# A change to a kernel

A Trainium2 kernel in raw Bass. Each change is traced through the code before it is run; then its result is given, and at the end why.

## The inputs

From the reference program:

~~~python
kernel_name = 'mk_seq_postln_d1_jaxref_r4_9f0d09'
~~~

The reference program's inputs, by name, type and shape:

~~~text
L0_attn_query: float32 [16, 512, 256]
L0_attn_wq: float32 [256, 256]
L0_attn_wk: float32 [256, 256]
L0_attn_wv: float32 [256, 256]
L0_attn_wo: float32 [256, 256]
L0_attn_Aq: float32 [256, 8]
L0_attn_Bq: float32 [8, 256]
L0_attn_Av: float32 [256, 8]
L0_attn_Bv: float32 [8, 256]
L0_ffn_W_exp: float32 [256, 1024]
L0_ffn_b_exp: float32 [1024]
L0_ffn_up_weights: float32 [10, 512, 2, 2]
L0_ffn_up_bias: float32 [1024]
L0_ffn_down_weights: float32 [10, 512, 2, 2]
L0_ffn_W_con: float32 [1024, 256]
L0_ffn_b_con: float32 [256]
L0_ffn_down_bias: float32 [256]
~~~

## The kernel

This version passes the check below. Parts that the changes do not touch are left out, as marked.

~~~python
import concourse.bass as bass
from concourse import mybir
from contextlib import ExitStack
FP32 = mybir.dt.float32
BF16 = mybir.dt.bfloat16
ALU = mybir.AluOpType
ACT = mybir.ActivationFunctionType
AX = mybir.AxisListType
B, T, D = 16, 512, 256
H, DH = 16, 16
HID = 1024
P = 128
NT = T // P
KD = D // P
NHT = HID // P
GH = 4
NG = H // GH
UG = 5
NU = NG * UG
LEAD = 8
R = 8
NPART = 3
PRODUCTS = [(0, 0), (1, 0), (2, 0), (0, 1), (1, 1), (0, 2)]
NK = len(PRODUCTS) * DH
EPS = 1e-5
LORA = 4.0
SCALE = 0.25
STAGES_IN = 7
STAGES_X = 3
NPAIR = HID // 2
DMA = 16
def pos(tile):
    return (tile + NT - 1) % NT
def steps(i, static):
    out = []
    def put(kind, b, n=0, top=B):
        if not static or 0 <= b < top:
            out.append((kind, b, n))
    def setup(when, kind, n=0):
        if static and i == when:
            out.append((kind, 0, n))
    first = {0: ("QK", i + 1, 0), 1: ("QK", i + 1, 2), 2: ("QK", i + 1, 3),
             4: ("W2", i - 2, 0), 5: ("W2", i - 2, 1), 6: ("W2", i - 2, 2), 7: ("W2", i - 2, 3),
             10: ("V", i + 1, 0), 11: ("WO", i - 1, 0), 12: ("WO", i - 1, 1),
             15: ("XT", i - 1, 0), 16: ("W1", i - 1, 0), 17: ("W1", i - 1, 2),
             18: ("W1", i - 1, 4), 19: ("W1", i - 1, 6)}
    second = {3: ("MT", i, 1), 8: ("MT", i, 2), 13: ("MT", i, 3), 18: ("MT", i + 1, 0)}
    third = {0: ("QK", i + 1, 1), 13: ("V", i + 1, 1), 15: ("XT", i - 1, 1), 16: ("W1", i - 1, 1),
             17: ("W1", i - 1, 3), 18: ("W1", i - 1, 5), 19: ("W1", i - 1, 7)}
    for t in range(NU):
        g, u = t // UG, t % UG
# ... lines 52 to 83 left out
            put(*third[t])
        if t == 0:
            put("GE", i - 2)
        if t == 1:
            put("ROPE", i + 1, 0)
            put("SPLIT", i + 1, 0)
            put("QKW", i + 1, 0)
        if t == 2:
            put("ROPE", i + 1, 1)
        if t == 3:
            put("SPLIT", i + 1, 1)
            put("QKW", i + 1, 1)
        if t == 5:
            put("FILL", i + 1, 0)
        if t == 6:
            put("SMOC", i - 1, 1)
        if t == 7:
            put("RCP", i - 1, 1)
            put("REC", i - 1, 1)
            put("LNA", i - 2, 1)
        if t == 8:
            put("ON", i - 1, 1)
            put("LNB", i - 2, 1)
            put("OUT", i - 2)
        if t == 12:
# ... lines 109 to 116 left out
            put("RCP", i, 0)
            put("REC", i, 0)
        if t == 18:
            put("ON", i, 0)
        if t % 2 and t < 2 * STAGES_IN:
            setup(-1, "BU", t // 2)
        if t in (4, 8, 12, 16):
            setup(-1, "BD", t // 4 - 1)
        if t in (2, 5, 8):
            setup(0, "BD", 4 + t // 3)
        if 1 <= t <= NHT:
            setup(0, "UM", t - 1)
        if t == NHT + 1:
            setup(0, "ZL")
        if t >= NHT:
            setup(0, "XU", t - NHT)
        if t == 0:
            setup(1, "XB")
        if t < 12:
            setup(1, "XD", t)
        if 1 <= t <= 4:
            setup(1, "UT", t - 1)
        if t == 12:
            for n in range(2):
                setup(1, "DM", n)
        if t in (13, 14, 15):
            for n in range(2 * (t - 12), 2 * (t - 11)):
                setup(1, "DM", n)
    return out
PER = {"QK": 4, "V": 2, "MT": NG, "WO": 2, "XT": KD, "W1": NHT, "W2": NT, "UM": NHT, "UT": 4, "DM": NHT}
def layer(nc, xT_d, x_d, wqk_d, wv_d, aqT_d, bq_d, avT_d, bv_d, wo_d, wexpT_d, bexp_d, upin_d,
          upx_d, upbias_d, dnin_d, dnx_d, wcon_d, bcon_d, dbias_d, cos_d, sin_d, ident_d, mask_d,
          out_d):
    ctx = ExitStack()
    with ctx:
        def sb(name, shape, dt=FP32):
            return ctx.enter_context(nc.sbuf_tensor(name, shape, dt))
        def pb(name, shape, dt=FP32):
            return ctx.enter_context(nc.psum_tensor(name, shape, dt))
        def sem(name):
            return ctx.enter_context(nc.semaphore(name))
        q_st = sb("q_st", [P, H, T], BF16)
        k_st = sb("k_st", [P, H, T], BF16)
        pT = sb("pT", [P, 2, UG, 2 * T])
        xT = sb("xT", [P, KD, T])
        cosT = sb("cosT", [P, T])
        sinT = sb("sinT", [P, T])
        rope_in = sb("rope_in", [P, 2, 4, T])
        rot = sb("rot", [P, 2, T])
        parts = sb("parts", [P, 2, NPART, 2, T], BF16)
# ... lines 167 to 177 left out
        gact = sb("gact", [P, NHT, T])
# ... lines 179 to 183 left out
        wqk = sb("wqk", [P, KD, 4 * P])
        wv = sb("wv", [P, KD, D])
# ... lines 186 to 188 left out
        bias_out = sb("bias_out", [P, D])
        gbias = sb("gbias", [P, NHT])
# ... lines 191 to 195 left out
        ve = sb("ve", [P, 2, NT])
        rstd = sb("rstd", [P, 2, NT])
        mhalf = sb("mhalf", [P, NT])
        lora_a = sb("lora_a", [R, 2, D])
        lora_b = sb("lora_b", [R, 2, D])
        w_x = sb("w_x", [P, 2, STAGES_X, 4, 4])
        b_x = sb("b_x", [P, NHT])
        b_t = sb("b_t", [P, 2, 4])
        b_u = sb("b_u", [P, 2, 4])
        mask = sb("mask", [P, 2 * P])
        tmp_x = sb("tmp_x", [P, 2, D])
        ga = gact[:, :, :].rearrange("p a c -> p (a c)")
        mat = [[ga[:, (2 * k + j) * HID:(2 * k + j + 1) * HID] for j in range(2)]
               for k in range(2)]
        win = [w1[:, :, :].rearrange("p a c -> p (a c)"), w2[:, :, :].rearrange("p a c -> p (a c)")]
# ... lines 211 to 218 left out
        ps_m = pb("ps_m", [P, T])
        ps_mb = ps_m[:, :].bitcast(BF16)
        qk_scr = nc.dram_tensor("qk_scr", (B, 2, NPART * DH, H, T), BF16, kind="Internal").ap()
        o_scr = nc.dram_tensor("o_scr", (B, NG, P, T), FP32, kind="Internal").ap()
        m_scr = nc.dram_tensor("m_scr", (B, NG, NPART * GH, T), BF16, kind="Internal").ap()
        r_scr = nc.dram_tensor("r_scr", (B, 2, 8, T), FP32, kind="Internal").ap()
# ... lines 225 to 229 left out
        sm_in, oc_in, rcp_done, rec_out = sem("sm_in"), sem("oc_in"), sem("rcp_done"), sem("rec_out")
        rb_in, on_done = sem("rb_in"), sem("on_done")
        mrow_out, mrow_in = sem("mrow_out"), sem("mrow_in")
        done = {k: sem(f"{k}_done") for k in PER}
        evac = {k: sem(f"{k}_evac") for k in PER}
# ... lines 235 to 242 left out
        lnd = [sem("ln1_done"), sem("ln2_done")]
        x1b_done, gelu_done, out_sent = sem("x1b_done"), sem("gelu_done"), sem("out_sent")
        c_in, w_in, wx_in, c_ready = sem("c_in"), sem("w_in"), sem("wx_in"), sem("c_ready")
        lo_in, wz_in = sem("lora_in"), sem("w_con_in")
        lora_mm, lora_add = sem("lora_mm"), sem("lora_add")
        win_in = [sem("up_w_in"), sem("down_w_in")]
        bf = [sem("up_stage"), sem("down_stage")]
        bx = [sem("up_cross"), sem("down_cross")]
        bb = sem("bias_stage")
        pool_c = sem("pool_c")
        passed = {nc.sync: sem("sp_passed"), nc.vector: sem("dve_passed"), nc.gpsimd: sem("pool_passed")}
        FILLN = 9 * DMA
        N_WX = 9
        block = ctx.enter_context(nc.Block())
        def each(eng, one):
            for i in (-1, 0, 1, 2):
                for s in steps(i, True):
                    one(s)
            with eng.Fori(3, B - 1) as i:
                for s in steps(i, False):
                    one(s)
            for i in (B - 1, B, B + 1):
                for s in steps(i, True):
                    one(s)
        def wait(eng, s, value):
            if isinstance(value, int) and value <= 0:
                return
            eng.wait_ge(s, value)
        def hold(eng, s, value):
            if isinstance(value, int):
                wait(eng, s, value)
            else:
                eng.wait_ge(s, value)
                eng.sem_inc(passed[eng], 1)
        @block.sync
        def _(sp):
            sp.dma_start(lora_a[:, 0, :], aqT_d).then_inc(lo_in, DMA)
            sp.dma_start(lora_a[:, 1, :], avT_d).then_inc(lo_in, DMA)
            sp.dma_start(lora_b[:, 0, :], bq_d).then_inc(lo_in, DMA)
            sp.dma_start(lora_b[:, 1, :], bv_d).then_inc(lo_in, DMA)
            sp.dma_start(wqk[:, :, :], wqk_d.rearrange("(k p) c -> p k c", p=P)).then_inc(w_in, DMA)
            sp.dma_start(xT[:, :, :], xT_d[0, :, :].rearrange("(k p) t -> p k t", p=P))\
              .then_inc(xT_in, DMA)
            sp.dma_start(cosT[:, :], cos_d).then_inc(w_in, DMA)
            sp.dma_start(sinT[:, :], sin_d).then_inc(w_in, DMA)
            sp.dma_start(wv[:, :, :], wv_d.rearrange("(k p) c -> p k c", p=P)).then_inc(w_in, DMA)
            sp.dma_start(ident[:, :], ident_d).then_inc(c_in, DMA)
            sp.dma_start(mask[:, :], mask_d).then_inc(c_in, DMA)
            sp.dma_start(wo[:, :, :], wo_d.rearrange("(k p) c -> p k c", p=P)).then_inc(wx_in, DMA)
            sp.dma_start(w_x[:, 0, :, :, :], upx_d).then_inc(wx_in, DMA)
            sp.dma_start(w_x[:, 1, :, :, :], dnx_d).then_inc(wx_in, DMA)
            sp.dma_start(gbias[:, :], upbias_d).then_inc(wx_in, DMA)
            sp.dma_start(b_x[:, :], bexp_d).then_inc(wx_in, DMA)
            sp.dma_start(bias_out[:, :], bcon_d.partition_broadcast(P)).then_inc(wx_in, DMA)
            sp.dma_start(tmp_x[:, 0, :], dbias_d.partition_broadcast(P)).then_inc(wx_in, DMA)
            for k in range(2):
                sp.dma_start(half_up[k][:, :, :],
                             wexpT_d[k * NPAIR:(k + 1) * NPAIR, :].rearrange("(b p) c -> p b c", p=P))\
                  .then_inc(wx_in, DMA)
            def one(step):
                kind, b, n = step
# ... lines 304 to 342 left out
                elif kind == "SMOC":
                    hold(sp, raw_out, DMA * (NG * b + 2 * n + 2))
                    hold(sp, done["WO"], 2 * b)
                    hold(sp, rcp_done, 2 * b + n)
                    both = o_scr[b, 2 * n:2 * n + 2, :, :].rearrange("g (h r) t -> (g h) r t", h=GH)
                    sp.dma_start(s_m[:, :], both[:, DH, :].rearrange("h (c t) -> h c t", c=8))\
                      .then_inc(sm_in, DMA)
                    sp.dma_start(o_c[:, n, :], both[:, 0:DH, :]).then_inc(oc_in, DMA)
                elif kind == "REC":
                    hold(sp, rcp_done, 2 * b + n + 1)
                    sp.dma_start(r_scr[b, n, :, :].rearrange("h (c t) -> (h c) t", c=8), r_m[:, :])\
                      .then_inc(rec_out, DMA)
                    hold(sp, rec_out, DMA * (2 * b + n + 1))
                    hold(sp, on_done, 2 * b)
                    sp.dma_start(r_b[:, n, :],
                                 r_scr[b, n, :, :].unsqueeze(1).broadcast_to([8, DH, T]))\
# ... lines 359 to 364 left out
            sp.wait_ge(out_sent, DMA * B)
        @block.tensor
        def _(pe):
            pe.wait_ge(lo_in, 4 * DMA)
            for n in range(2 * KD):
                w, k = n // KD, n % KD
                if n:
                    pe.wait_ge(lora_add, n)
                pe.matmul(ps_m[:, 0:D], lora_a[:, w, k * P:(k + 1) * P], lora_b[:, w, :],
                          start=True, stop=True).then_inc(lora_mm, 1)
            pe.wait_ge(lora_add, 2 * KD)
            last = [None]
            def one(step):
# ... lines 378 to 401 left out
                    def s_mm(off, qt, k0, k1, start):
                        h = hd
                        return pe.matmul(ps_s[:, off:off + (k1 - k0)],
                                         q_st[0:NK, h, pos(qt) * P:(pos(qt) + 1) * P],
                                         k_st[0:NK, h, k0:k1], start=start, stop=False,
                                         skip_group_check=True)
                    def s_mask(o, cols):
                        m = maskb[:, 0:P] if cols == P else \
                            maskb[:, :].rearrange("p (a c) -> p a c", a=2)
                        return pe.matmul(o, identb[:, :], m, start=False, stop=True,
                                         skip_group_check=True)
                    def pairs(bank):
                        return ps_s[:, bank * T:(bank + 1) * T].rearrange("p (a c) -> p a c", a=2)
# ... lines 415 to 436 left out
                    def t_mm(off, h, kt, q0, q1, start):
                        return pe.matmul(dst[:, off:off + (q1 - q0)],
                                         k_st[0:NK + NPART, h, pos(kt) * P:(pos(kt) + 1) * P],
                                         q_st[0:NK + NPART, h, q0:q1], start=start, stop=True,
                                         skip_group_check=True)
# ... lines 442 to 503 left out
                elif kind == "UM":
                    if n == 0:
                        pe.wait_ge(bf[0], 6 * STAGES_IN + 1)
                        pe.wait_ge(wx_in, DMA * N_WX)
                    m_up = mat[0][STAGES_IN % 2][:, n * P:(n + 1) * P]
                    pe.matmul(ps_m[:, 0:D], m_up, tile_up[n], start=True, stop=True)
                    pe.matmul(ps_m[:, D:D + 1], m_up, b_x[:, n:n + 1], start=False, stop=True,
                              skip_group_check=True).then_inc(done["UM"], 1)
                elif kind == "UT":
                    if n == 0:
                        pe.wait_ge(bx[0], 12 * 4)
                    k, half = n // 2, n % 2
                    for t in range(4):
# ... lines 517 to 535 left out
                    one(s)
        @block.scalar
        def _(act):
            act.dma_start(win[0], upin_d[0, :].partition_broadcast(P)).then_inc(win_in[0], DMA)
            def one(step):
                kind, b, n = step
                if kind == "ST":
                    g, u = n // UG, n % UG
                    act.wait_ge(st_done, NU * b + n + 1)
                    if u == 0:
                        wait(act, pv_done, NG * b + g - 1)
                    act.activation(pT[:, g % 2, u, :], ps_t[:, n % 2, :], ACT.Exp, scale=SCALE)\
                       .then_inc(exp_done, 1)
                elif kind == "OE":
                    act.wait_ge(pv_done, NG * b + n + 1)
                    wait(act, raw_out, DMA * (NG * b + n))
                    act.activation(o_raw[:, :], ps_o[:, :], ACT.Copy).then_inc(o_evac, 1)
                elif kind == "V":
                    act.wait_ge(done["V"], 2 * b + n + 1)
                    wait(act, vcopy, b)
                    act.activation(v_new[:, 2 * n:2 * n + 2, :].rearrange("p a c -> p (a c)"),
                                   ps_m[:, :], ACT.Copy).then_inc(evac["V"], 1)
                elif kind == "VC":
                    wait(act, pv_done, NG * b)
                    act.wait_ge(evac["V"], 2 * b + 2)
                    act.wait_ge(pool_c, 1)
                    act.activation(v_aug[:, :, :, 0:DH],
                                   v_new[:, :, :].rearrange("p a (h d) -> p a h d", h=H), ACT.Copy)\
                       .then_inc(vcopy, 1)
                elif kind == "SPLIT":
                    act.wait_ge(rope_done, 2 * b + n + 1)
                    wait(act, qk_out, DMA * (2 * b - 1 + n))
                    act.activation(parts[:, n, 0, :, :], rot[:, :, :], ACT.Copy).then_inc(p1_done, 1)
                    act.wait_ge(r1_done, 2 * b + n + 1)
                    act.activation(parts[:, n, 1, :, :], rot[:, :, :], ACT.Copy).then_inc(p2_done, 1)
                elif kind == "XT":
                    act.wait_ge(done["XT"], 2 * b + n + 1)
                    wait(act, done["W1"], NHT * b)
                    act.activation(x1T[:, n, :], ps_m[:, :], ACT.Copy).then_inc(evac["XT"], 1)
                elif kind == "GE":
                    act.wait_ge(evac["W1"], NHT * (b + 1))
                    act.activation(gact[:, :, :], gact[:, :, :], ACT.Gelu).then_inc(gelu_done, 1)
                elif kind == "BU" and n + 1 < STAGES_IN:
                    act.wait_ge(bf[0], 6 * (n + 1))
                    act.dma_start(win[0], upin_d[n + 1, :].partition_broadcast(P))\
                       .then_inc(win_in[0], DMA)
            each(act, one)
        @block.vector
        def _(dve):
            dve.wait_ge(w_in, 4 * DMA)
            for n in range(2 * KD):
                dst = (wqk, wv)[n // KD][:, n % KD, 0:D]
                dve.wait_ge(lora_mm, n + 1)
                dve.scalar_tensor_tensor(out=dst, in0=ps_m[:, 0:D], scalar=LORA, in1=dst,
                                         op0=ALU.mult, op1=ALU.add).then_inc(lora_add, 1)
            dve.wait_ge(c_in, DMA * 2)
            dve.tensor_copy(identb[:, :], ident[:, :]).then_inc(c_ready, 1)
            dve.tensor_copy(maskb[:, :], mask[:, :]).then_inc(c_ready, 1)
            dve.memset(k_st[96:P, :, :], 1.0).then_inc(c_ready, 1)
            dve.tensor_copy(mat[0][0].rearrange("p (b c) -> p b c", b=NHT),
                            ident[:, :].unsqueeze(1).broadcast_to([P, NHT, P])).then_inc(bf[0], 1)
            def one(step):
                kind, b, n = step
                if kind == "S":
                    g, u = n // UG, n % UG
# ... lines 601 to 622 left out
                elif kind == "MT":
                    dve.wait_ge(done["MT"], NG * b + n + 1)
                    wait(dve, mrow_out, DMA * (NG * b + n))
                    dve.tensor_copy(m_row[:, :], ps_mb[0:NPART * GH, 0:T]).then_inc(evac["MT"], 1)
                elif kind == "QK":
                    dve.wait_ge(done["QK"], 4 * b + n + 1)
                    if n % 2 == 0:
                        wait(dve, rope_done, 2 * b + n // 2 - 1)
                    a, c = ((0, cosT), (1, sinT)) if n % 2 == 0 else ((2, sinT), (3, cosT))
                    dve.tensor_tensor(rope_in[:, n // 2, a[0], :], ps_m[:, :], a[1][:, :], ALU.mult)
                    dve.tensor_tensor(rope_in[:, n // 2, c[0], :], ps_m[:, :], c[1][:, :], ALU.mult)\
                       .then_inc(evac["QK"], 1)
                elif kind == "SPLIT":
                    dve.wait_ge(p1_done, 2 * b + n + 1)
                    dve.tensor_tensor(rot[:, :, :], rot[:, :, :], parts[:, n, 0, :, :], ALU.subtract)\
                       .then_inc(r1_done, 1)
                    dve.wait_ge(p2_done, 2 * b + n + 1)
                    dve.tensor_tensor(parts[:, n, 2, :, :], rot[:, :, :], parts[:, n, 1, :, :],
                                      ALU.subtract).then_inc(p3_done, 1)
                elif kind == "RCP":
                    dve.wait_ge(sm_in, DMA * (2 * b + n + 1))
                    wait(dve, rec_out, DMA * (2 * b + n))
                    dve.reciprocal(r_m[:, :], s_m[:, :]).then_inc(rcp_done, 1)
                elif kind == "WO":
                    dve.wait_ge(done["WO"], 2 * b + n + 1)
                    if n == 0:
                        dve.wait_ge(xres_in, DMA * (b + 1))
                        wait(dve, x1b_done, b)
                        wait(dve, done["XT"], 2 * b)
                    dve.tensor_tensor(x1[:, 2 * n:2 * n + 2, :].rearrange("p a c -> p (a c)"),
                                      ps_m[:, :],
                                      x_res[:, 2 * n:2 * n + 2, :].rearrange("p a c -> p (a c)"),
                                      ALU.add).then_inc(evac["WO"], 1)
                elif kind == "W1":
                    dve.wait_ge(done["W1"], NHT * b + n + 1)
                    if n == 0:
                        wait(dve, done["W2"], NT * b)
                    dve.tensor_scalar(gact[:, n, :], ps_m[:, :], gbias[:, n:n + 1], None, ALU.add)\
                       .then_inc(evac["W1"], 1)
                elif kind == "W2":
                    dve.wait_ge(done["W2"], NT * b + n + 1)
# ... lines 664 to 689 left out
                    butterfly_in(dve, 0, n, mat[0], win[0], win_in[0], bf[0], tmp_v)
                elif kind == "UM":
                    dve.wait_ge(done["UM"], n + 1)
                    dve.tensor_copy(b_x[:, n:n + 1], ps_m[:, D:D + 1]).then_inc(bb, 1)
                    dve.tensor_copy(tile_up[n], ps_m[:, 0:D]).then_inc(evac["UM"], 1)
                    if n == 0:
                        dve.tensor_tensor(bias_out[:, :], bias_out[:, :], tmp_x[:, 0, :], ALU.add)\
                           .then_inc(c_ready, 1)
                        dve.wait_ge(c_ready, 4)
                elif kind == "UT":
                    k, half = n // 2, n % 2
                    dve.wait_ge(done["UT"], n + 1)
                    dve.tensor_copy(w1[:, k, T * half:T * (half + 1)], ps_m[:, :]).then_inc(evac["UT"], 1)
                elif kind == "DM":
                    dve.wait_ge(done["DM"], n + 1)
                    dve.tensor_copy(w2[:, n, :], ps_m[:, 0:D]).then_inc(evac["DM"], 1)
# ... lines 706 to 713 left out
                elif kind == "XB":
                    dve.wait_ge(bb, NHT)
                    c = NHT
                    for st in range(STAGES_X):
                        pairs = b_x[:, :].rearrange("p (n x k) -> p n x k", x=2, k=2 ** st)
                        for half in range(2):
                            for x in range(2):
                                w = w_x[:, 0, st, 2 * half + x, :].rearrange("p (n k) -> p n k", k=2 ** st)
                                o = b_t[:, half, :] if x == 0 else b_u[:, half, :]
                                dve.tensor_tensor(o.rearrange("p (n k) -> p n k", k=2 ** st),
                                                  pairs[:, :, x, :], w, ALU.mult).then_inc(bb, 1)
                                c += 1
                        dve.wait_ge(bb, c)
                        for half in range(2):
                            dve.tensor_tensor(pairs[:, :, half, :],
                                              b_t[:, half, :].rearrange("p (n k) -> p n k", k=2 ** st),
                                              b_u[:, half, :].rearrange("p (n k) -> p n k", k=2 ** st),
                                              ALU.add).then_inc(bb, 1)
                            c += 1
                        dve.wait_ge(bb, c)
                    dve.tensor_tensor(gbias[:, :], gbias[:, :], b_x[:, :], ALU.add).then_inc(c_ready, 1)
                    dve.wait_ge(c_ready, 5)
            each(dve, one)
        @block.gpsimd
        def _(pool):
            pool.memset(mhalf[:, :], -0.5)
            pool.memset(v_aug[:, :, :, :], 1.0).then_inc(pool_c, 1)
            pool.dma_start(win[1], dnin_d[0, :].partition_broadcast(P)).then_inc(win_in[1], DMA)
            pool.wait_ge(c_in, DMA * 2)
            pool.tensor_copy(mat[1][0].rearrange("p (b c) -> p b c", b=NHT),
                             ident[:, :].unsqueeze(1).broadcast_to([P, NHT, P])).then_inc(bf[1], 1)
            def one(step):
                kind, b, n = step
                if kind == "ST":
                    g, u = n // UG, n % UG
                    hold(pool, exp_done, NU * b + n + 1)
                    if u < GH:
                        v = pT[:, g % 2, u, 3 * P:6 * P].rearrange("p (a c) -> p a c", a=3)
                    else:
                        v = pT[:, g % 2, u, :].rearrange("p (a c) -> p a c", a=GH)[:, :, 0:P]
                    pool.affine_select(out=v, in_=v, compare_op=ALU.is_ge, fill=0.0, base=0,
                                       pattern=[[0, 3 if u < GH else GH], [1, P]],
                                       channel_multiplier=-1).then_inc(mask_done, 1)
                elif kind == "ROPE":
                    pool.wait_ge(evac["QK"], 4 * b + 2 * n + 2)
                    wait(pool, p3_done, 2 * b + n)
                    pool.tensor_tensor(rot[:, 0, :], rope_in[:, n, 0, :], rope_in[:, n, 2, :], ALU.subtract)
                    pool.tensor_tensor(rot[:, 1, :], rope_in[:, n, 1, :], rope_in[:, n, 3, :], ALU.add)\
                        .then_inc(rope_done, 1)
                elif kind == "ON":
                    pool.wait_ge(rb_in, DMA * (2 * b + n + 1))
                    pool.wait_ge(oc_in, DMA * (2 * b + n + 1))
                    pool.tensor_tensor(o_c[:, n, :], o_c[:, n, :], r_b[:, n, :], ALU.mult)\
                        .then_inc(on_done, 1)
                elif kind == "LNA":
                    pool.wait_ge(ve1[n], b + 1)
                    pool.tensor_tensor(rstd[:, n, :], ve[:, n, :], mhalf[:, :], ALU.pow)\
                        .then_inc(pw1[n], 1)
                elif kind == "LNB" and n == 0:
                    pool.wait_ge(lnd[0], b + 1)
                    pool.wait_ge(c_ready, 4)
                    wait(pool, evac["W2"], NT * b)
                    pool.tensor_tensor(x1b[:, :, :], x1[:, :, :],
                                       bias_out[:, :].unsqueeze(1).broadcast_to([P, NT, D]), ALU.add)\
                        .then_inc(x1b_done, 1)
                elif kind == "BD":
                    butterfly_in(pool, 1, n, mat[1], win[1], win_in[1], bf[1], tmp_p)
                    if n + 1 < STAGES_IN:
                        pool.dma_start(win[1], dnin_d[n + 1, :].partition_broadcast(P))\
                            .then_inc(win_in[1], DMA)
            each(pool, one)
def butterfly_in(eng, which, s, mat, w, w_in, count, tmp):
    wv = w.rearrange("p (x k) -> p x k", x=4)
    t = tmp.rearrange("p (x k) -> p x k", x=2)
    size = 2 ** s if which == 0 else 2 ** (STAGES_IN - 1 - s)
    src = mat[s % 2].rearrange("p (n x k) -> p n x k", x=2, k=size)
    dst = mat[(s + 1) % 2].rearrange("p (n x k) -> p n x k", x=2, k=size)
    n = 1 + 6 * s
    eng.wait_ge(w_in, DMA * (s + 1))
    for half in range(2):
        eng.wait_ge(count, n)
        for x in range(2):
            eng.tensor_tensor(t[:, x, :].rearrange("p (n k) -> p n k", k=size), src[:, :, x, :],
                              wv[:, 2 * half + x, :].rearrange("p (n k) -> p n k", k=size),
                              ALU.mult).then_inc(count, 1)
            n += 1
        eng.wait_ge(count, n)
        eng.tensor_tensor(dst[:, :, half, :], t[:, 0, :].rearrange("p (n k) -> p n k", k=size),
                          t[:, 1, :].rearrange("p (n k) -> p n k", k=size), ALU.add).then_inc(count, 1)
        n += 1
    if which == 1:
        eng.wait_ge(count, n)
def cross(eng, tiles, w, st, p, tmp, count, n):
    size = 2 ** st
    a = (p // size) * 2 * size + p % size
    first, second = tiles[a], tiles[a + size]
    if n:
        eng.wait_ge(count, n)
    eng.tensor_scalar(tmp[:, 0, :], second, w[:, st, 1, p:p + 1], None, ALU.mult).then_inc(count, 1)
    eng.tensor_scalar(tmp[:, 1, :], first, w[:, st, 2, p:p + 1], None, ALU.mult).then_inc(count, 1)
    eng.wait_ge(count, n + 2)
    eng.scalar_tensor_tensor(out=first, in0=first, scalar=w[:, st, 0, p:p + 1], in1=tmp[:, 0, :],
                             op0=ALU.mult, op1=ALU.add).then_inc(count, 1)
    eng.scalar_tensor_tensor(out=second, in0=second, scalar=w[:, st, 3, p:p + 1], in1=tmp[:, 1, :],
                             op0=ALU.mult, op1=ALU.add).then_inc(count, 1)
def kernel(**inputs):
# ... lines 820 to 822 left out
    def inp(name):
        return np.asarray(inputs["L0_" + name])
# ... lines 825 to 831 left out
    eo = np.concatenate([even, even + 1])
    wqk = np.concatenate([inp("attn_wq")[:, eo], inp("attn_wk")[:, eo]], axis=1)
    def stage_weights(w, turned):
        w = w.reshape(w.shape[0], NPAIR, 4).transpose(0, 2, 1)
        return w[:, [0, 2, 1, 3]] if turned else w
    up, down = stage_weights(inp("ffn_up_weights"), False), stage_weights(inp("ffn_down_weights"), True)
    def across(w):
        return w[STAGES_IN:].reshape(STAGES_X, 4, 4, P).transpose(3, 0, 1, 2)
    i = np.arange(0, DH, 2, dtype=np.float32) / DH
    theta = order.astype(np.float32)[:, None] / np.float32(10000.0) ** i[None, :]
    theta = np.repeat(theta.T.astype(np.float64), H, axis=0)
    tri = np.where(np.arange(P)[None, :] > np.arange(P)[:, None], np.float32(-1e30), np.float32(0))
    arrays = {
        "xT": xT,
        "x": xp,
        "wqk": wqk,
        "wv": inp("attn_wv"),
        "aqT": inp("attn_Aq").T,
        "bq": inp("attn_Bq")[:, eo],
        "avT": inp("attn_Av").T,
        "bv": inp("attn_Bv"),
        "wo": inp("attn_wo"),
        "wexpT": inp("ffn_W_exp").T,
        "bexp": inp("ffn_b_exp").reshape(NHT, P).T,
        "upin": up[:STAGES_IN].reshape(STAGES_IN, 4 * NPAIR),
        "upx": across(up),
        "upbias": inp("ffn_up_bias").reshape(NHT, P).T,
        "dnin": down[STAGES_IN - 1::-1].reshape(STAGES_IN, 4 * NPAIR),
        "dnx": across(down),
        "wcon": inp("ffn_W_con"),
        "bcon": inp("ffn_b_con"),
        "dbias": inp("ffn_down_bias"),
        "cos": np.cos(theta).astype(np.float32),
        "sin": np.sin(theta).astype(np.float32),
        "ident": np.eye(P, dtype=np.float32),
        "mask": np.concatenate([tri, tri], axis=1),
    }
    nc = bacc.Bacc("TRN2", target_bir_lowering=False, num_devices=1)
    args = []
    for name in arrays:
        arrays[name] = np.ascontiguousarray(arrays[name])
        a = arrays[name]
        args.append(nc.dram_tensor(f"in_{name}", a.shape, mybir.dt.from_np(a.dtype), kind="ExternalInput").ap())
    args.append(nc.dram_tensor("out_0", (B, T, D), FP32, kind="ExternalOutput").ap())
# ... lines 876 to 880 left out
~~~

## The check

Each version is built for the chip and then run in the instruction-level simulator with its race detector on. The run must end, and the outputs must be finite and agree with the reference within bounds. A version can fail by a data race, a semaphore race, a deadlock, NaN or inf, wrong values, a read of memory that it has not written, or a refusal by the build. The simulator fills memory that was never written with NaN and refuses most reads of bytes that still belong to an earlier tile.

## Change 1, to the kernel above

~~~diff
--- before.py
+++ after.py
@@ -31,6 +31,16 @@
 DMA = 16
 def pos(tile):
     return (tile + NT - 1) % NT
+def spread(when, kind, first, per):
+    return [(when, first + k, kind, sum(per[:k]), c) for k, c in enumerate(per)]
+SETUP_UNITS = (
+    [(-1, 1, "BU", 0, 2), (-1, 6, "BU", 2, 3), (-1, 7, "BU", 5, 3)] +
+    [(0, t, "BU", 8 + t, 1) for t in range(6)] +
+    [(-1, 2, "BD", 0, 2), (-1, 6, "BD", 2, 2), (-1, 7, "BD", 4, 1)] +
+    [(0, t, "BD", 5 + t, 1) for t in range(9)] +
+    spread(0, "UM", 6, [1] * NHT) + [(0, 14, "ZL", 0, 1)] +
+    spread(0, "XU", 14, [2] * 6) + [(1, 0, "XB", 0, 1)] + spread(1, "UT", 1, [1] * 4) +
+    spread(1, "XD", 0, [1] * 12) + spread(1, "DM", 12, [2] * 4))
 def steps(i, static):
     out = []
     def put(kind, b, n=0, top=B):
@@ -43,9 +53,9 @@
              4: ("W2", i - 2, 0), 5: ("W2", i - 2, 1), 6: ("W2", i - 2, 2), 7: ("W2", i - 2, 3),
              10: ("V", i + 1, 0), 11: ("WO", i - 1, 0), 12: ("WO", i - 1, 1),
              15: ("XT", i - 1, 0), 16: ("W1", i - 1, 0), 17: ("W1", i - 1, 2),
-             18: ("W1", i - 1, 4), 19: ("W1", i - 1, 6)}
+             14: ("V", i + 1, 1), 18: ("W1", i - 1, 4), 19: ("W1", i - 1, 6)}
     second = {3: ("MT", i, 1), 8: ("MT", i, 2), 13: ("MT", i, 3), 18: ("MT", i + 1, 0)}
-    third = {0: ("QK", i + 1, 1), 13: ("V", i + 1, 1), 15: ("XT", i - 1, 1), 16: ("W1", i - 1, 1),
+    third = {0: ("QK", i + 1, 1), 15: ("XT", i - 1, 1), 16: ("W1", i - 1, 1),
              17: ("W1", i - 1, 3), 18: ("W1", i - 1, 5), 19: ("W1", i - 1, 7)}
     for t in range(NU):
         g, u = t // UG, t % UG
@@ -84,16 +94,17 @@
             put(*third[t])
         if t == 0:
             put("GE", i - 2)
-        if t == 1:
-            put("ROPE", i + 1, 0)
-            put("SPLIT", i + 1, 0)
-            put("QKW", i + 1, 0)
-        if t == 2:
-            put("ROPE", i + 1, 1)
-        if t == 3:
-            put("SPLIT", i + 1, 1)
-            put("QKW", i + 1, 1)
-        if t == 5:
+        for n in range(2):
+            if t == 3 * n + 1:
+                put("ROPE", i + 1, n)
+                put("PART0", i + 1, n)
+            if t == 3 * n + 2:
+                put("RES1", i + 1, n)
+                put("PART1", i + 1, n)
+            if t == 3 * n + 3:
+                put("PART2", i + 1, n)
+                put("QKW", i + 1, n)
+        if t == 7:
             put("FILL", i + 1, 0)
         if t == 6:
             put("SMOC", i - 1, 1)
@@ -102,6 +113,8 @@
             put("REC", i - 1, 1)
             put("LNA", i - 2, 1)
         if t == 8:
+            put("RB", i - 1, 1)
+        if t == 9:
             put("ON", i - 1, 1)
             put("LNB", i - 2, 1)
             put("OUT", i - 2)
@@ -117,36 +130,17 @@
             put("RCP", i, 0)
             put("REC", i, 0)
         if t == 18:
+            put("RB", i, 0)
+        if t == 19:
             put("ON", i, 0)
-        if t % 2 and t < 2 * STAGES_IN:
-            setup(-1, "BU", t // 2)
-        if t in (4, 8, 12, 16):
-            setup(-1, "BD", t // 4 - 1)
-        if t in (2, 5, 8):
-            setup(0, "BD", 4 + t // 3)
-        if 1 <= t <= NHT:
-            setup(0, "UM", t - 1)
-        if t == NHT + 1:
-            setup(0, "ZL")
-        if t >= NHT:
-            setup(0, "XU", t - NHT)
-        if t == 0:
-            setup(1, "XB")
-        if t < 12:
-            setup(1, "XD", t)
-        if 1 <= t <= 4:
-            setup(1, "UT", t - 1)
-        if t == 12:
-            for n in range(2):
-                setup(1, "DM", n)
-        if t in (13, 14, 15):
-            for n in range(2 * (t - 12), 2 * (t - 11)):
-                setup(1, "DM", n)
+        for when, at, kind, n, count in SETUP_UNITS:
+            if t == at:
+                for k in range(n, n + count):
+                    setup(when, kind, k)
     return out
 PER = {"QK": 4, "V": 2, "MT": NG, "WO": 2, "XT": KD, "W1": NHT, "W2": NT, "UM": NHT, "UT": 4, "DM": NHT}
-def layer(nc, xT_d, x_d, wqk_d, wv_d, aqT_d, bq_d, avT_d, bv_d, wo_d, wexpT_d, bexp_d, upin_d,
-          upx_d, upbias_d, dnin_d, dnx_d, wcon_d, bcon_d, dbias_d, cos_d, sin_d, ident_d, mask_d,
-          out_d):
+def layer(nc, xT_d, x_d, wqk_d, wv_d, lora_d, wo_d, wexpT_d, upin_d, dnin_d, wx_d, bx_d, wcon_d,
+          bout_d, cs_d, ident_d, mask_d, out_d):
     ctx = ExitStack()
     with ctx:
         def sb(name, shape, dt=FP32):
@@ -159,8 +153,7 @@
         k_st = sb("k_st", [P, H, T], BF16)
         pT = sb("pT", [P, 2, UG, 2 * T])
         xT = sb("xT", [P, KD, T])
-        cosT = sb("cosT", [P, T])
-        sinT = sb("sinT", [P, T])
+        cs = sb("cs", [P, 2, T])
         rope_in = sb("rope_in", [P, 2, 4, T])
         rot = sb("rot", [P, 2, T])
         parts = sb("parts", [P, 2, NPART, 2, T], BF16)
@@ -196,10 +189,9 @@
         ve = sb("ve", [P, 2, NT])
         rstd = sb("rstd", [P, 2, NT])
         mhalf = sb("mhalf", [P, NT])
-        lora_a = sb("lora_a", [R, 2, D])
-        lora_b = sb("lora_b", [R, 2, D])
+        lora = sb("lora", [R, 4, D])
         w_x = sb("w_x", [P, 2, STAGES_X, 4, 4])
-        b_x = sb("b_x", [P, NHT])
+        b_x = sb("b_x", [P, 2, NHT])
         b_t = sb("b_t", [P, 2, 4])
         b_u = sb("b_u", [P, 2, 4])
         mask = sb("mask", [P, 2 * P])
@@ -243,16 +235,16 @@
         lnd = [sem("ln1_done"), sem("ln2_done")]
         x1b_done, gelu_done, out_sent = sem("x1b_done"), sem("gelu_done"), sem("out_sent")
         c_in, w_in, wx_in, c_ready = sem("c_in"), sem("w_in"), sem("wx_in"), sem("c_ready")
-        lo_in, wz_in = sem("lora_in"), sem("w_con_in")
+        lo_in, cs_in, wz_in = sem("lora_in"), sem("cos_in"), sem("w_con_in")
         lora_mm, lora_add = sem("lora_mm"), sem("lora_add")
-        win_in = [sem("up_w_in"), sem("down_w_in")]
+        win_in = [[sem(f"{w}_w{half}_in") for half in range(2)] for w in ("up", "down")]
         bf = [sem("up_stage"), sem("down_stage")]
         bx = [sem("up_cross"), sem("down_cross")]
         bb = sem("bias_stage")
         pool_c = sem("pool_c")
         passed = {nc.sync: sem("sp_passed"), nc.vector: sem("dve_passed"), nc.gpsimd: sem("pool_passed")}
         FILLN = 9 * DMA
-        N_WX = 9
+        N_WX = 6
         block = ctx.enter_context(nc.Block())
         def each(eng, one):
             for i in (-1, 0, 1, 2):
@@ -276,25 +268,16 @@
                 eng.sem_inc(passed[eng], 1)
         @block.sync
         def _(sp):
-            sp.dma_start(lora_a[:, 0, :], aqT_d).then_inc(lo_in, DMA)
-            sp.dma_start(lora_a[:, 1, :], avT_d).then_inc(lo_in, DMA)
-            sp.dma_start(lora_b[:, 0, :], bq_d).then_inc(lo_in, DMA)
-            sp.dma_start(lora_b[:, 1, :], bv_d).then_inc(lo_in, DMA)
-            sp.dma_start(wqk[:, :, :], wqk_d.rearrange("(k p) c -> p k c", p=P)).then_inc(w_in, DMA)
+            sp.dma_start(lora[:, :, :], lora_d).then_inc(lo_in, DMA)
             sp.dma_start(xT[:, :, :], xT_d[0, :, :].rearrange("(k p) t -> p k t", p=P))\
               .then_inc(xT_in, DMA)
-            sp.dma_start(cosT[:, :], cos_d).then_inc(w_in, DMA)
-            sp.dma_start(sinT[:, :], sin_d).then_inc(w_in, DMA)
-            sp.dma_start(wv[:, :, :], wv_d.rearrange("(k p) c -> p k c", p=P)).then_inc(w_in, DMA)
+            sp.dma_start(cs[:, :, :], cs_d).then_inc(cs_in, DMA)
             sp.dma_start(ident[:, :], ident_d).then_inc(c_in, DMA)
             sp.dma_start(mask[:, :], mask_d).then_inc(c_in, DMA)
             sp.dma_start(wo[:, :, :], wo_d.rearrange("(k p) c -> p k c", p=P)).then_inc(wx_in, DMA)
-            sp.dma_start(w_x[:, 0, :, :, :], upx_d).then_inc(wx_in, DMA)
-            sp.dma_start(w_x[:, 1, :, :, :], dnx_d).then_inc(wx_in, DMA)
-            sp.dma_start(gbias[:, :], upbias_d).then_inc(wx_in, DMA)
-            sp.dma_start(b_x[:, :], bexp_d).then_inc(wx_in, DMA)
-            sp.dma_start(bias_out[:, :], bcon_d.partition_broadcast(P)).then_inc(wx_in, DMA)
-            sp.dma_start(tmp_x[:, 0, :], dbias_d.partition_broadcast(P)).then_inc(wx_in, DMA)
+            sp.dma_start(w_x[:, :, :, :, :], wx_d).then_inc(wx_in, DMA)
+            sp.dma_start(b_x[:, :, :], bx_d).then_inc(wx_in, DMA)
+            sp.dma_start(tmp_x[:, :, :], bout_d.partition_broadcast(P)).then_inc(wx_in, DMA)
             for k in range(2):
                 sp.dma_start(half_up[k][:, :, :],
                              wexpT_d[k * NPAIR:(k + 1) * NPAIR, :].rearrange("(b p) c -> p b c", p=P))\
@@ -343,7 +326,7 @@
                 elif kind == "SMOC":
                     hold(sp, raw_out, DMA * (NG * b + 2 * n + 2))
                     hold(sp, done["WO"], 2 * b)
-                    hold(sp, rcp_done, 2 * b + n)
+                    hold(sp, on_done, 2 * b + n)
                     both = o_scr[b, 2 * n:2 * n + 2, :, :].rearrange("g (h r) t -> (g h) r t", h=GH)
                     sp.dma_start(s_m[:, :], both[:, DH, :].rearrange("h (c t) -> h c t", c=8))\
                       .then_inc(sm_in, DMA)
@@ -352,6 +335,7 @@
                     hold(sp, rcp_done, 2 * b + n + 1)
                     sp.dma_start(r_scr[b, n, :, :].rearrange("h (c t) -> (h c) t", c=8), r_m[:, :])\
                       .then_inc(rec_out, DMA)
+                elif kind == "RB":
                     hold(sp, rec_out, DMA * (2 * b + n + 1))
                     hold(sp, on_done, 2 * b)
                     sp.dma_start(r_b[:, n, :],
@@ -365,12 +349,12 @@
             sp.wait_ge(out_sent, DMA * B)
         @block.tensor
         def _(pe):
-            pe.wait_ge(lo_in, 4 * DMA)
+            pe.wait_ge(lo_in, DMA)
             for n in range(2 * KD):
                 w, k = n // KD, n % KD
                 if n:
                     pe.wait_ge(lora_add, n)
-                pe.matmul(ps_m[:, 0:D], lora_a[:, w, k * P:(k + 1) * P], lora_b[:, w, :],
+                pe.matmul(ps_m[:, 0:D], lora[:, w, k * P:(k + 1) * P], lora[:, 2 + w, :],
                           start=True, stop=True).then_inc(lora_mm, 1)
             pe.wait_ge(lora_add, 2 * KD)
             last = [None]
@@ -507,7 +491,7 @@
                         pe.wait_ge(wx_in, DMA * N_WX)
                     m_up = mat[0][STAGES_IN % 2][:, n * P:(n + 1) * P]
                     pe.matmul(ps_m[:, 0:D], m_up, tile_up[n], start=True, stop=True)
-                    pe.matmul(ps_m[:, D:D + 1], m_up, b_x[:, n:n + 1], start=False, stop=True,
+                    pe.matmul(ps_m[:, D:D + 1], m_up, b_x[:, 0, n:n + 1], start=False, stop=True,
                               skip_group_check=True).then_inc(done["UM"], 1)
                 elif kind == "UT":
                     if n == 0:
@@ -536,7 +520,12 @@
                     one(s)
         @block.scalar
         def _(act):
-            act.dma_start(win[0], upin_d[0, :].partition_broadcast(P)).then_inc(win_in[0], DMA)
+            act.dma_start(wqk[:, :, :], wqk_d.rearrange("(k p) c -> p k c", p=P)).then_inc(w_in, DMA)
+            act.dma_start(wv[:, :, :], wv_d.rearrange("(k p) c -> p k c", p=P)).then_inc(w_in, DMA)
+            for half in range(2):
+                act.dma_start(win[0][:, HID * half:HID * (half + 1)],
+                              upin_d[0, HID * half:HID * (half + 1)].partition_broadcast(P))\
+                   .then_inc(win_in[0][half], DMA)
             def one(step):
                 kind, b, n = step
                 if kind == "ST":
@@ -562,27 +551,34 @@
                     act.activation(v_aug[:, :, :, 0:DH],
                                    v_new[:, :, :].rearrange("p a (h d) -> p a h d", h=H), ACT.Copy)\
                        .then_inc(vcopy, 1)
-                elif kind == "SPLIT":
+                elif kind == "PART0":
                     act.wait_ge(rope_done, 2 * b + n + 1)
                     wait(act, qk_out, DMA * (2 * b - 1 + n))
                     act.activation(parts[:, n, 0, :, :], rot[:, :, :], ACT.Copy).then_inc(p1_done, 1)
+                elif kind == "PART1":
                     act.wait_ge(r1_done, 2 * b + n + 1)
                     act.activation(parts[:, n, 1, :, :], rot[:, :, :], ACT.Copy).then_inc(p2_done, 1)
                 elif kind == "XT":
                     act.wait_ge(done["XT"], 2 * b + n + 1)
                     wait(act, done["W1"], NHT * b)
                     act.activation(x1T[:, n, :], ps_m[:, :], ACT.Copy).then_inc(evac["XT"], 1)
+                elif kind == "W1" and n % 2:
+                    act.wait_ge(done["W1"], NHT * b + n + 1)
+                    act.activation(gact[:, n, :], ps_m[:, :], ACT.Identity, bias=gbias[:, n:n + 1])\
+                       .then_inc(evac["W1"], 1)
                 elif kind == "GE":
                     act.wait_ge(evac["W1"], NHT * (b + 1))
                     act.activation(gact[:, :, :], gact[:, :, :], ACT.Gelu).then_inc(gelu_done, 1)
-                elif kind == "BU" and n + 1 < STAGES_IN:
-                    act.wait_ge(bf[0], 6 * (n + 1))
-                    act.dma_start(win[0], upin_d[n + 1, :].partition_broadcast(P))\
-                       .then_inc(win_in[0], DMA)
+                elif kind == "BU" and n + 2 < 2 * STAGES_IN:
+                    act.wait_ge(bf[0], 3 * n + 3)
+                    act.dma_start(win[0][:, HID * (n % 2):HID * (n % 2 + 1)],
+                                  upin_d[n // 2 + 1, HID * (n % 2):HID * (n % 2 + 1)]
+                                  .partition_broadcast(P)).then_inc(win_in[0][n % 2], DMA)
             each(act, one)
         @block.vector
         def _(dve):
-            dve.wait_ge(w_in, 4 * DMA)
+            dve.memset(k_st[96:P, :, :], 1.0).then_inc(c_ready, 1)
+            dve.wait_ge(w_in, 2 * DMA)
             for n in range(2 * KD):
                 dst = (wqk, wv)[n // KD][:, n % KD, 0:D]
                 dve.wait_ge(lora_mm, n + 1)
@@ -591,9 +587,9 @@
             dve.wait_ge(c_in, DMA * 2)
             dve.tensor_copy(identb[:, :], ident[:, :]).then_inc(c_ready, 1)
             dve.tensor_copy(maskb[:, :], mask[:, :]).then_inc(c_ready, 1)
-            dve.memset(k_st[96:P, :, :], 1.0).then_inc(c_ready, 1)
             dve.tensor_copy(mat[0][0].rearrange("p (b c) -> p b c", b=NHT),
                             ident[:, :].unsqueeze(1).broadcast_to([P, NHT, P])).then_inc(bf[0], 1)
+            dve.wait_ge(cs_in, DMA)
             def one(step):
                 kind, b, n = step
                 if kind == "S":
@@ -628,14 +624,15 @@
                     dve.wait_ge(done["QK"], 4 * b + n + 1)
                     if n % 2 == 0:
                         wait(dve, rope_done, 2 * b + n // 2 - 1)
-                    a, c = ((0, cosT), (1, sinT)) if n % 2 == 0 else ((2, sinT), (3, cosT))
-                    dve.tensor_tensor(rope_in[:, n // 2, a[0], :], ps_m[:, :], a[1][:, :], ALU.mult)
-                    dve.tensor_tensor(rope_in[:, n // 2, c[0], :], ps_m[:, :], c[1][:, :], ALU.mult)\
+                    a, c = ((0, 0), (1, 1)) if n % 2 == 0 else ((2, 1), (3, 0))
+                    dve.tensor_tensor(rope_in[:, n // 2, a[0], :], ps_m[:, :], cs[:, a[1], :], ALU.mult)
+                    dve.tensor_tensor(rope_in[:, n // 2, c[0], :], ps_m[:, :], cs[:, c[1], :], ALU.mult)\
                        .then_inc(evac["QK"], 1)
-                elif kind == "SPLIT":
+                elif kind == "RES1":
                     dve.wait_ge(p1_done, 2 * b + n + 1)
                     dve.tensor_tensor(rot[:, :, :], rot[:, :, :], parts[:, n, 0, :, :], ALU.subtract)\
                        .then_inc(r1_done, 1)
+                elif kind == "PART2":
                     dve.wait_ge(p2_done, 2 * b + n + 1)
                     dve.tensor_tensor(parts[:, n, 2, :, :], rot[:, :, :], parts[:, n, 1, :, :],
                                       ALU.subtract).then_inc(p3_done, 1)
@@ -653,7 +650,7 @@
                                       ps_m[:, :],
                                       x_res[:, 2 * n:2 * n + 2, :].rearrange("p a c -> p (a c)"),
                                       ALU.add).then_inc(evac["WO"], 1)
-                elif kind == "W1":
+                elif kind == "W1" and n % 2 == 0:
                     dve.wait_ge(done["W1"], NHT * b + n + 1)
                     if n == 0:
                         wait(dve, done["W2"], NT * b)
@@ -690,10 +687,10 @@
                     butterfly_in(dve, 0, n, mat[0], win[0], win_in[0], bf[0], tmp_v)
                 elif kind == "UM":
                     dve.wait_ge(done["UM"], n + 1)
-                    dve.tensor_copy(b_x[:, n:n + 1], ps_m[:, D:D + 1]).then_inc(bb, 1)
+                    dve.tensor_copy(b_x[:, 0, n:n + 1], ps_m[:, D:D + 1]).then_inc(bb, 1)
                     dve.tensor_copy(tile_up[n], ps_m[:, 0:D]).then_inc(evac["UM"], 1)
                     if n == 0:
-                        dve.tensor_tensor(bias_out[:, :], bias_out[:, :], tmp_x[:, 0, :], ALU.add)\
+                        dve.tensor_tensor(bias_out[:, :], tmp_x[:, 1, :], tmp_x[:, 0, :], ALU.add)\
                            .then_inc(c_ready, 1)
                         dve.wait_ge(c_ready, 4)
                 elif kind == "UT":
@@ -715,7 +712,7 @@
                     dve.wait_ge(bb, NHT)
                     c = NHT
                     for st in range(STAGES_X):
-                        pairs = b_x[:, :].rearrange("p (n x k) -> p n x k", x=2, k=2 ** st)
+                        pairs = b_x[:, 0, :].rearrange("p (n x k) -> p n x k", x=2, k=2 ** st)
                         for half in range(2):
                             for x in range(2):
                                 w = w_x[:, 0, st, 2 * half + x, :].rearrange("p (n k) -> p n k", k=2 ** st)
@@ -731,14 +728,17 @@
                                               ALU.add).then_inc(bb, 1)
                             c += 1
                         dve.wait_ge(bb, c)
-                    dve.tensor_tensor(gbias[:, :], gbias[:, :], b_x[:, :], ALU.add).then_inc(c_ready, 1)
+                    dve.tensor_tensor(gbias[:, :], b_x[:, 1, :], b_x[:, 0, :], ALU.add).then_inc(c_ready, 1)
                     dve.wait_ge(c_ready, 5)
             each(dve, one)
         @block.gpsimd
         def _(pool):
             pool.memset(mhalf[:, :], -0.5)
             pool.memset(v_aug[:, :, :, :], 1.0).then_inc(pool_c, 1)
-            pool.dma_start(win[1], dnin_d[0, :].partition_broadcast(P)).then_inc(win_in[1], DMA)
+            for half in range(2):
+                pool.dma_start(win[1][:, HID * half:HID * (half + 1)],
+                               dnin_d[0, HID * half:HID * (half + 1)].partition_broadcast(P))\
+                    .then_inc(win_in[1][half], DMA)
             pool.wait_ge(c_in, DMA * 2)
             pool.tensor_copy(mat[1][0].rearrange("p (b c) -> p b c", b=NHT),
                              ident[:, :].unsqueeze(1).broadcast_to([P, NHT, P])).then_inc(bf[1], 1)
@@ -778,31 +778,27 @@
                         .then_inc(x1b_done, 1)
                 elif kind == "BD":
                     butterfly_in(pool, 1, n, mat[1], win[1], win_in[1], bf[1], tmp_p)
-                    if n + 1 < STAGES_IN:
-                        pool.dma_start(win[1], dnin_d[n + 1, :].partition_broadcast(P))\
-                            .then_inc(win_in[1], DMA)
+                    if n + 2 < 2 * STAGES_IN:
+                        pool.dma_start(win[1][:, HID * (n % 2):HID * (n % 2 + 1)],
+                                       dnin_d[n // 2 + 1, HID * (n % 2):HID * (n % 2 + 1)]
+                                       .partition_broadcast(P)).then_inc(win_in[1][n % 2], DMA)
             each(pool, one)
-def butterfly_in(eng, which, s, mat, w, w_in, count, tmp):
+def butterfly_in(eng, which, m, mat, w, w_in, count, tmp):
+    s, half = m // 2, m % 2
     wv = w.rearrange("p (x k) -> p x k", x=4)
     t = tmp.rearrange("p (x k) -> p x k", x=2)
     size = 2 ** s if which == 0 else 2 ** (STAGES_IN - 1 - s)
     src = mat[s % 2].rearrange("p (n x k) -> p n x k", x=2, k=size)
     dst = mat[(s + 1) % 2].rearrange("p (n x k) -> p n x k", x=2, k=size)
-    n = 1 + 6 * s
-    eng.wait_ge(w_in, DMA * (s + 1))
-    for half in range(2):
-        eng.wait_ge(count, n)
-        for x in range(2):
-            eng.tensor_tensor(t[:, x, :].rearrange("p (n k) -> p n k", k=size), src[:, :, x, :],
-                              wv[:, 2 * half + x, :].rearrange("p (n k) -> p n k", k=size),
-                              ALU.mult).then_inc(count, 1)
-            n += 1
-        eng.wait_ge(count, n)
-        eng.tensor_tensor(dst[:, :, half, :], t[:, 0, :].rearrange("p (n k) -> p n k", k=size),
-                          t[:, 1, :].rearrange("p (n k) -> p n k", k=size), ALU.add).then_inc(count, 1)
-        n += 1
-    if which == 1:
-        eng.wait_ge(count, n)
+    eng.wait_ge(w_in[half], DMA * (s + 1))
+    eng.wait_ge(count, 1 + 3 * m)
+    for x in range(2):
+        eng.tensor_tensor(t[:, x, :].rearrange("p (n k) -> p n k", k=size), src[:, :, x, :],
+                          wv[:, 2 * half + x, :].rearrange("p (n k) -> p n k", k=size),
+                          ALU.mult).then_inc(count, 1)
+    eng.wait_ge(count, 3 + 3 * m)
+    eng.tensor_tensor(dst[:, :, half, :], t[:, 0, :].rearrange("p (n k) -> p n k", k=size),
+                      t[:, 1, :].rearrange("p (n k) -> p n k", k=size), ALU.add).then_inc(count, 1)
 def cross(eng, tiles, w, st, p, tmp, count, n):
     size = 2 ** st
     a = (p // size) * 2 * size + p % size
@@ -846,23 +842,16 @@
         "x": xp,
         "wqk": wqk,
         "wv": inp("attn_wv"),
-        "aqT": inp("attn_Aq").T,
-        "bq": inp("attn_Bq")[:, eo],
-        "avT": inp("attn_Av").T,
-        "bv": inp("attn_Bv"),
+        "lora": np.stack([inp("attn_Aq").T, inp("attn_Av").T, inp("attn_Bq")[:, eo], inp("attn_Bv")], axis=1),
         "wo": inp("attn_wo"),
         "wexpT": inp("ffn_W_exp").T,
-        "bexp": inp("ffn_b_exp").reshape(NHT, P).T,
         "upin": up[:STAGES_IN].reshape(STAGES_IN, 4 * NPAIR),
-        "upx": across(up),
-        "upbias": inp("ffn_up_bias").reshape(NHT, P).T,
         "dnin": down[STAGES_IN - 1::-1].reshape(STAGES_IN, 4 * NPAIR),
-        "dnx": across(down),
+        "wx": np.stack([across(up), across(down)], axis=1),
+        "bx": np.stack([inp("ffn_b_exp").reshape(NHT, P).T, inp("ffn_up_bias").reshape(NHT, P).T], axis=1),
         "wcon": inp("ffn_W_con"),
-        "bcon": inp("ffn_b_con"),
-        "dbias": inp("ffn_down_bias"),
-        "cos": np.cos(theta).astype(np.float32),
-        "sin": np.sin(theta).astype(np.float32),
+        "bout": np.stack([inp("ffn_b_con"), inp("ffn_down_bias")]),
+        "cs": np.stack([np.cos(theta), np.sin(theta)], axis=1).astype(np.float32),
         "ident": np.eye(P, dtype=np.float32),
         "mask": np.concatenate([tri, tri], axis=1),
     }
~~~

### Trace

1. Hunks in order.
 - `SETUP_UNITS` replaces the inline `setup` calls. BU and BD become 14 half-stage units each.
 - `V` n=1 moves from `third[13]` to `first[14]`.
 - `SPLIT` becomes PART0/RES1/PART1/PART2. FILL moves from t=5 to 7, ON/LNB/OUT from 8 to 9, ON n=0 from 18 to 19, and RB is split from REC.
 - Input DMAs are merged: `lora`, `cs`, `w_x`, `b_x`, `tmp_x`. `wqk` and `wv` move to the scalar queue.
 - `win_in` becomes four semaphores, `cs_in` is new, and `N_WX` is 6.
 - SMOC holds `on_done` instead of `rcp_done`.
 - ScalarE evacuates the odd `W1` tiles.
 - The `k_st` memset moves first on VectorE.
 - `gbias` and `bias_out` are computed instead of loaded.
 - `butterfly_in` does one half and drops its trailing wait.
 - The host arrays are stacked.

2. Unit counts. BU: (-1,1) gives 0,1; (-1,6) gives 2,3,4; (-1,7) gives 5,6,7; i=0, t=0..5 gives 8..13. BD: 0,1; 2,3; 4; then 5..13 at i=0, t=0..8. Each has 14 units in ascending order. UM runs at t=6..13, XU two each at t=14..19, UT at t=1..4, XD at t=0..11, DM two each at t=12..15. The totals 8, 12, 4, 12, 8 agree with the old ones.

3. Does UM's `pe.wait_ge(bf[0], 6 * STAGES_IN + 1)` still name the end? `bf[0]` gets 1 from the ident copy and 3 per unit: 1 + 42 = 43, which is the waited value. Unit 13 is listed at t=5, before UM at t=6.

4. Weight halves. Unit m reads `wv[:, 2 * half + x, :]` with k=512, so columns 1024·half to 1024·half+1023, exactly one DMA's slice. ScalarE reloads after `act.wait_ge(bf[0], 3 * n + 3)`. Unit 0 starts at 1, its two multiplies reach 3, and 3·0+3 = 3. Unit 7: 22 rises to 24 = 3·7+3. Last reload n=11: 36 = 1+33+2, and the row is 11//2+1 = 6, half 1, read by unit 13 on `DMA * 7`. The semaphore of half 1 gets 1 + 6 DMAs, 7·16. Each has one DMA in flight, since the reload follows the use. The shared-semaphore danger that the Trainium skill's DMA page describes does not arise.

5. Was the trailing wait removed from the Pool version needed? The reload overwrites only weights read by the multiplies, and `eng.wait_ge(count, 3 + 3 * m)` before the add proves both complete. The next unit waits `1 + 3 * m`, which covers the last add before `tmp` or `src` is reused across Q7 cores. What `tmp_p` aliases is in left-out lines, so its later user after unit 13 is not named here.

6. ROPE chain, b=0. ROPE n=0 at t=1 raises `rope_done` to 1; PART0 writes part 0; RES1 (t=2) waits `p1_done` 1 and changes `rot`; PART1 waits `r1_done` 1; PART2 (t=3) waits `p2_done` 1. ROPE n=1 at t=4 waits `p3_done` 1 before rewriting `rot`. VectorE's own write of `rot` before PART2 is proven complete through `r1_done` to ScalarE and back by `p2_done`. For b=5, n=1: PART0 waits `qk_out` 16·10, the previous write-out of that `parts` half. QKW n=1 is at t=6 and FILL at 7, in that order.

7. SMOC, REC, RB, ON. SMOC(b,n) holds `on_done` 2b+n. That follows ON of the previous half, which waited `rb_in`, whose DMA followed `rec_out`, which followed `rcp_done`; so `s_m` is free, and `oc_in` has no other DMA in flight. Can it cycle? SMOC(b,1) at t=6 needs ON(b,0), now t=19 of the iteration before. RB at t=8 and 18 precedes ON at 9 and 19. WO at t=11 still follows ON at 9. `r_b[:, n]` reuse is held by `on_done` 2b. No backward edge appears.

8. Odd W1 on ScalarE. `evac["W1"]` now has increments from two engines. Is the wait ambiguous? There is one `ps_m`; tile 1 is written only after tile 0 is evacuated. That evacuation wait in PE's step code is left out, but its count is unchanged. The chain is VectorE 1, PE, `done["W1"]` 2, ScalarE 2, PE, and so on, so increments are ordered. GE waits for 8(b+1). `gbias` is written by XB with `dve.wait_ge(c_ready, 5)` before VectorE's tile 0, so tile 1's bias read follows through PE. `gact` of the earlier batch was read by W2 on PE, ahead of W1 in the same queue, and VectorE's tile 0 waits `done["W2"]`. An Identity activation with a [P,1] bias reading PSUM and writing SBUF is legal.

9. `mat` shares `gact`. DM reads `mat[1][1]`, tiles 6 and 7, at i=1, t=12..15. W1(0) begins at t=16, later on PE, so the overwrite follows.

10. Merged inputs. `wx_in`: wo, w_x, b_x, tmp_x and two half_up make 6 = `N_WX`. `w_in`: wqk and wv make 2, and VectorE waits `2 * DMA`. `wait_ge(cs_in, DMA)` comes before the first QK evacuation. PE waits `lo_in` for one DMA. PE reads wqk after `lora_add`, hence after `w_in`. `tmp_x` is read in UM n=0 after PE's `wx_in` wait; `c_ready` 4 completes that add before XU. `b_x[:, 0]` and `[:, 1]` come from the same DMA.

11. Shapes. `lora` (8,4,256), rows Aq, Av, Bq, Bv, used as `w` and `2 + w`. `cs` (128,2,512) with cos first; `((0, 0), (1, 1))` and `((2, 1), (3, 0))` reproduce cos, sin, sin, cos. `wx` (128,2,3,4,4). `bx` (128,2,8), expansion bias first, as used by `b_x[:, 0]`. `bout` (2,256), only summed. The array order matches the new `layer` parameters one for one.

12. `c_ready` order. The memset is now increment 1, identb 2, maskb 3; 4 and 5 are unchanged. A wait of 3 or more is indifferent to the order. Any waits on it in left-out lines cannot be checked.

13. V n=1 at t=14. Its evacuation waits `done["V"]` 2b+2. VC waits `pv_done` NG*b, the whole preceding batch, so it belongs after t=19 and still follows. The placement of VC itself is left out.

14. BU now reaches i=0, t=5, where `tmp_v` stays live. What it aliases is left out; no printed line overlaps it.

15. Weighing. No printed access lacks an order. The riskiest new access is ScalarE's write of `gact[:, n, :]` with the shared `evac["W1"]`, closed by `act.wait_ge(done["W1"], NHT * b + n + 1)` behind PE's serial use of `ps_m`. What remains lies in left-out lines: any `c_ready` waits there and the scratch aliases. The forecast is that the run ends with matching outputs.

Verdict before the run: it passes the check (chance of passing: 80 in 100).

### Result

The version passed the check.

## Why change 1 passed

A near version failed with a semaphore race:

~~~text
SemaphoreRace: SP (I-755) increments semaphore 112:oc_in from 464 to 480 and is not ordered after Pool (I-5916)'s wait for it >= 464, which can be met by SP (I-697) (incremented it to 464) and also by this update: on hardware the wait may pass after either.
~~~

From that version to this one:

~~~diff
--- before.py
+++ after.py
@@ -327,5 +327,5 @@
                     hold(sp, raw_out, DMA * (NG * b + 2 * n + 2))
                     hold(sp, done["WO"], 2 * b)
-                    hold(sp, rcp_done, 2 * b + n)
+                    hold(sp, on_done, 2 * b + n)
                     both = o_scr[b, 2 * n:2 * n + 2, :, :].rearrange("g (h r) t -> (g h) r t", h=GH)
                     sp.dma_start(s_m[:, :], both[:, DH, :].rearrange("h (c t) -> h c t", c=8))\
~~~

The place that could most easily have broken is `oc_in`, one semaphore raised by both halves' copies into `o_c`. Pool's "ON" waits `DMA * (2 * b + n + 1)`. For b=14, n=0 that is 464; "SMOC" for b=14, n=1 raises 464 to 480.

The near version held `rcp_done, 2 * b + n`, here 29. That proves the reciprocal of half 0 ran, which waits on `sm_in` and on an earlier `rec_out`. It says nothing of `oc_in` or of Pool's wait, so the 480 increment was unordered with the wait for 464, exactly the message's pair.

This version holds `on_done, 2 * b + n`. `on_done` 29 is raised by "ON" after its `oc_in` wait, so that wait has passed before SP issues the second copy. The deciding rule is the message's: an increment that could also meet a wait must be ordered after it, or after the increments that the wait counted.

The kernel before the change also held `rcp_done` and passed. There "ON" for n=0 stood at t=18 and now stands at t=19. Likely a Pool mask step after it led through PE and `raw_out` to SP; those placements are left out.

The Trainium skill's DMA page says two in-flight DMAs sharing a semaphore can fill a wait early; whether the near version's two copies can be in flight together on trn2 is not shown here (not run).

The trace in hindsight. The forecast was right. Step 7 decided it: `on_done` 2b+n follows "ON" of the previous half, so "`oc_in` has no other DMA in flight". It quoted `rb_in` for that "ON" and left the `pool.wait_ge(oc_in, ...)` line, which closes the wait itself, unquoted. Steps 5, 8, 9, 13 and 14 rested partly on left-out lines: PE's evacuation wait, DM's reads, VC's placement and what `tmp_p` and `tmp_v` alias. The pass settles these doubts for the simulator only.

To carry over. When a consumer step is moved later and two DMAs share one semaphore, check that the second DMA's issuer waits on something raised after the consumer's wait on the first, or after the first DMA's own increments, not on a sibling step that waits on a different semaphore.
